# A change to a kernel

A Trainium2 kernel in raw Bass. Each change is traced through the code before it is run; then its result is given, and at the end why.

## The inputs

The reference program's inputs, by name, type and shape:

~~~text
L0_attn_x: float32 [2, 1024, 256]
L0_attn_slope_rate: float32 [16, 1, 1]
L0_attn_W_qkvu: float32 [1024, 256]
L0_attn_W_out: float32 [256, 256]
L0_ffn_wg: float32 [8, 256]
L0_ffn_sh_gate: float32 [512, 256]
L0_ffn_sh_up: float32 [512, 256]
L0_ffn_sh_down: float32 [256, 512]
L0_ffn_ex_gate: float32 [8, 512, 256]
L0_ffn_ex_up: float32 [8, 512, 256]
L0_ffn_ex_down: float32 [8, 256, 512]
L0_c: float32 [2, 256]
L0_wmod: float32 [256, 1536]
~~~

## The kernel

This version passes the check below. Parts that the changes do not touch are left out, as marked.

~~~python
import numpy as np
from contextlib import ExitStack
import concourse.bass as bass
from concourse import mybir
P = 128
B, S, D = 2, 1024, 256
KD = D // P
NH, DH = 16, 16
HP = P // DH
NT = B * S // P
NC = S // P
NE, FF, NSH = 8, 512, 8
KF = FF // P
TOP = 2
PIECE = KD * FF
NPIECE = 3
SLOT = 2 * NPIECE * PIECE
SECOND_DOWN = 3 * SLOT
HOMES = [x * SLOT + (2 * PIECE if x >= 3 else 0) for x in range(NE)]
FIRST_HOME = HOMES[-1] + SLOT
SHARED_AT = NE * SLOT + 4 * NH * P
NG = TOP * NT + NE - 1
ROW = 2 * D
LN_EPS, RMS_EPS = 1e-5, 1e-6
GT = 4
NA = 12
NF = NT + NG
N_IT = NT + 5
GN = GT * P
NV = 2 * (D + DH)
HALF = 2 * (3 * KD * GN) + 2 * GT * NV
RING = (5, 4, 7, 6)
NXG = 4
NXT = 3
PARTS_AT, SCALED_AT = (2, 9, 11, 13), (0, 1, 2, 3)
COPIES = NH + 7
PASSES = ((0, 0), (0, 1), (1, 0))
def build(nc, t):
    f32, bf16, i32, u32, u8 = mybir.dt.float32, mybir.dt.bfloat16, mybir.dt.int32, mybir.dt.uint32, mybir.dt.uint8
    ALU, ACT, AX = mybir.AluOpType, mybir.ActivationFunctionType, mybir.AxisListType
    ctx = ExitStack()
    with ctx:
        def sb(name, shape, dt=f32):
            return ctx.enter_context(nc.sbuf_tensor(name, shape, dt))
        def sem(name):
            return ctx.enter_context(nc.semaphore(name))
        wx = sb("wx", [P, SHARED_AT + SLOT], bf16)
        WX_AT = nc.lookup_mloc("wx").addr
        att = wx[:, 0:SHARED_AT].bitcast(f32)
        at = [0]
        def in_att(n):
            at[0] += n
            return att[:, at[0] - n:at[0]]
# ... lines 54 to 74 left out
        def keep(name):
            return kept[:, kept_at[name]:kept_at[name] + KEPT_PARTS[name]]
# ... lines 77 to 102 left out
        def carve(n, dt=f32):
            words = n if dt == f32 else n // 2
            used[0] += words
            return tmp[:, used[0] - words:used[0]] if dt == f32 else tmp[:, used[0] - words:used[0]].bitcast(dt)
        def two_t():
            return carve(2 * D).rearrange("p (a k n) -> p a k n", a=2, k=KD)
# ... lines 109 to 129 left out
        def at_tmp(word, n, dt=f32):
            return tmp[:, word:word + n] if dt == f32 else tmp[:, word:word + n].bitcast(dt)
        xT = [at_tmp(0, D, bf16), at_tmp(D, D, bf16), w_parts[:, KD * 4 * D - D:].bitcast(bf16)]
        sg = [at_tmp(516, FF), at_tmp(1540, FF)]
        hf = [at_tmp(1028, FF), at_tmp(5128, FF)]
        hs = [at_tmp(2052, FF, bf16), at_tmp(2564, FF, bf16)]
        xg = [at_tmp(w + i * (D + TOP), D + TOP, u32) for w in (3076, 4104) for i in range(2)]
        yb = [at_tmp(3592 + i * D, D) for i in range(2)]
        mark_low = [woutg[:].rearrange("p b k n -> p (b k n)").bitcast(bf16).rearrange("p (n m) -> p n m", n=NT),
                    w_parts[:, 0:NT * P // 2].bitcast(bf16).rearrange("p (n m) -> p n m", n=NT)]
# ... lines 140 to 144 left out
        def home(x, q):
            at_ = HOMES[x] + 2 * q * PIECE
            return wx[:, at_:at_ + 2 * PIECE].bitcast(f32)
# ... lines 148 to 151 left out
        def route(n, dt=f32):
            rused[0] += n
            a = rt[:, rused[0] - n:rused[0]]
            return a if dt == f32 else a.bitcast(dt)
        def route3(dt=f32):
            return route(NT * NE, dt).rearrange("p (t e) -> p t e", t=NT)
# ... lines 158 to 175 left out
        key, rank = route(NE), route(NE)
        ahead, turn_of = (route(NE * NE).rearrange("p (a b) -> p a b", a=NE) for _ in range(2))
        tiles_ahead = rest.rearrange("p t e -> p (t e)")[:, 0:NE * NE].rearrange("p (a b) -> p a b", a=NE)
        order_f = route(NE + 1)
        assert rused[0] <= KD * 4 * D - D
        order = sb("order", [1, NE + 1], i32)
        slot_of = sb("slot_of", [1, NG], i32)
        src_i = sb("src_i", [P, NG], u32)
        ustrict = sb("ustrict", [P, P], bf16)
        onesb = sb("onesb", [P, P], bf16)
        ps = ctx.enter_context(nc.psum_tensor("ps", [P, 8, 512], f32))
        def half(bank, at, n=P):
            return ps[:, bank, at:at + n]
        names = ("decay_tables_loaded lag_loaded ident_loaded u_weights_loaded decay_zeros decay_row_made decay_stored decay_loaded "
                 "idle_zeroed c_exp c_one c_inverse qkvu_loaded wout_loaded c_loaded tables_loaded wmod_cols_loaded wmod_rows_loaded "
                 "values_zeroed late_values_zeroed first_whole first_u_taken tables_made c_silu eps_set decays_made key_decay_made "
                 "woutg_made mod_cols mod_products mod_rows_taken mod_rows_stored mod_rows mod_sign mod_size mod_small "
                 "ln1_stats ln1_moments ln1_root ln1_inverse ln1_shift ln1_rows ln1_turned inputs_high part_low "
                 "projected u_taken v_taken qk_whole qk_high qkvu_high qkvu_low "
                 "q_masked q_summed q_decayed k_turned k_decayed scores weighted values_added "
                 "kv_product state_made state_masked state_decayed squares y_gated "
                 "out_product rms_root rms_inverse x1_made ln2_stats ln2_moments ln2_root ln2_inverse "
                 "ln2_shift ln2_rows h2_scaled h2_made h2_high h2_low h2_turned h2_taken logit_product "
                 "logits_taken counts_loaded expert_high expert_low "
                 "shared_loaded down_loaded shared_high shared_low routing routing_exp ranks rows_found "
                 "low_marked tile_marked marks_weighted gate_product "
                 "up_product gate_silu inner_made inner_high inner_low "
                 "weight_made down_product shared_taken result_made gate_difference gate_made x1_stored weights_stored rows_added "
                 "second_scaled shared_scaled x1_added base_stored last_taken last_loaded last_summed out_stored").split()
        s = {n: sem("s_" + n) for n in names}
        s_xg = [sem(f"s_xg{i}") for i in range(NXG)]
        s_turned = [sem(f"s_turned{i}") for i in range(NXT)]
        s_x = [sem(f"s_xin{g}") for g in range(NT // GT)]
        s_rows = [sem(f"s_rows{i}") for i in range(NT // 4)]
        s_ld = [sem(f"s_ld{q}") for q in range(NPIECE)]
        TURN_BANKS = ((0, 1), (2, 3))
        KT_BANK, OUT_BANK, O_BANK, H_BANK = 5, 4, 6, 7
        GATE_BANKS, UP_BANKS, DOWN_BANKS, FREE_BANK = (1, 3), (2, 5), (6, 4), 7
        block = ctx.enter_context(nc.Block())
        def wait(eng, name, value):
            if not isinstance(value, int) or value > 0:
                eng.wait_ge(s[name] if isinstance(name, str) else name, value)
        def token_group(i):
            return i // B + NT // GT // B * (i % B)
        def tile_of(n):
            c, b = n // B, n % B
            return c + NC * b, b, B * (c // GT) + b, c % GT
        def group_start(n):
            return (n // B) % GT == 0
        WHOLE = {}
        for kind, i in (("h", 0), ("h", 1), ("qk", 0), ("h", 2), ("qk", 1), ("h", 3), ("qk", 2), ("qk", 3)):
            for j in range(KD if kind == "h" else 2 * KD):
                WHOLE[kind, i, j] = len(WHOLE)
        def low_of(kind, i, j):
            return WHOLE[kind, i, j] + 1
        def zeros_beside(x, par):
            at_ = (DH, D)[par]
            return vz[x][:, :, at_:at_ + D].rearrange("p t (g z) -> p t g z", z=2 * DH)[:, :, :, 0:DH]
        def mine(n, last=NT):
            return 0 <= n < last
        NSTATE = NT - B
        def attention_over(e):
            e.wait_ge(s["logits_taken"], NT)
            e.wait_ge(s["h2_low"], NT)
            e.wait_ge(s["h2_high"], NT)
            e.wait_ge(s["h2_turned"], NT)
            e.wait_ge(s["x1_made"], NT)
        FIRST_RANK = 4
        def routed(f):
            return NA <= f < NA + NG
        def shared_of(f):
            return f if f < NA else f - NG
        def is_tile(f):
            return 0 <= f < NF
        def down_free(e, f):
            if routed(f - 2):
                wait(e, "result_made", f - 1 - NA)
            elif f - 2 < NA:
                wait(e, "shared_taken", f - 1)
            else:
                wait(e, "last_taken", shared_of(f - 2) + 1 - NA)
        def weights(part, low):
            return low * NPIECE * PIECE + part * PIECE
        def shared_part(whole_, at_):
            return whole_, wx[:, at_[0]:at_[0] + PIECE], wx[:, at_[1]:at_[1] + PIECE]
        def both_halves(c):
            return early_rows.rearrange("p (b c d) -> p b c d", b=B, d=D)[:, :, c:c + 2].rearrange("p b c d -> p b (c d)")
        SHARED_PARTS = [shared_part(both_halves(NC - 4), [SHARED_AT + weights(2, a) for a in range(2)]),
# ... lines 264 to 266 left out
        SHARED_PARTS_AT = PARTS_AT
        PIECES_AT = {NA - 4 + q: ((0, q),) for q in range(NPIECE)}
        PIECES_AT.update({NA - 1 + 4 * (x - 1) + q: ((x, q),) for x in range(1, NE) for q in range(NPIECE)})
        ROUTING_AT = {4: 13, 5: 2, 6: 6, 7: 7, 8: 5, 9: 5, 10: 4}
        EARLY_PICKS = 6
        RANK_AT, MARK_AT, FIND_AT, EXP_AT = 4, 6, 9, 5
        RT_PICKED, RT_BEHIND, RT_PLACED, RT_WEIGHTS, RT_ORDER, RT_COLUMNS, RT_SLOTS, RT_FLAGS = 23, 24, 36, 41, 47, 52, 57, 59
        @block.sync
        def _(e):
            xin = t["x"].rearrange("(t p) d -> p t d", p=P)
            def load_x(i):
                g = token_group(i)
                e.dma_start(xres[:, GT * g:GT * (g + 1), :], xin[:, GT * g:GT * (g + 1), :]).then_inc(s_x[i], 16)
# ... lines 280 to 320 left out
            def turn_rows(f):
                if routed(f):
                    j = f - NA
                    e.wait_ge(s_xg[j % NXG], 16 * (j // NXG + 1))
                    rows = xg[j % NXG][:, 0:D].bitcast(bf16)
                else:
                    g = shared_of(f)
                    e.wait_ge(s["h2_high"], g + 1)
                    e.wait_ge(s["h2_low"], g + 1)
                    rows = h2s[:, tile_of(g)[0]]
                wait(e, "up_product", f - NXT + 1)
                e.dma_start_transpose(xT[f % NXT].rearrange("p (m n) -> p m n", n=P), rows).then_inc(s_turned[f % NXT], 16)
            def load_expert(n, x):
                for q in range(NPIECE):
                    wait(e, s_ld[q], 16 * n)
                    e.dma_start(home(x, q), t["wexp"][x, :, q, :]).then_inc(s_ld[q], 16)
# ... lines 337 to 348 left out
                load_expert(x - 1, x)
                if x > 3:
                    turn_rows(x - 1)
            e.wait_ge(s["shared_low"], len(SHARED_PARTS))
            load_expert(NE - 1, 0)
            turn_rows(NE - 1)
            turn_rows(NE)
            out_of = t["out"][0:B * S, :].rearrange("(t p) d -> p t d", p=P)
            last_of = [slice(NA // B + NC * b, NC + NC * b) for b in range(B)]
            e.wait_ge(s["x1_made"], NT)
            for b in range(B):
                e.dma_start(out_of[:, last_of[b], :], xres[:, last_of[b], :]).then_inc(s["x1_stored"], 16)
            e.dma_start(t["out"][B * S:B * S + P, :], xres[:, 0, :]).then_inc(s["x1_stored"], 16)
            turn_rows(NE + 1)
            turn_rows(NE + 2)
            e.wait_ge(s["routing"], RT_WEIGHTS)
            e.dma_start(t["h2rows"][:, D:].rearrange("(t p) d -> p t d", p=P), w12.bitcast(u32)).then_inc(s["weights_stored"], 16)
            turn_rows(NE + 3)
            turned_behind = {NA - 6: (0,), NA - 5: (1,), NA - 4: (2, 3), NA - 3: (4,), NA - 1: (5,)}
            for g in range(NA):
                tile = tile_of(g)[0]
                e.wait_ge(s["x1_added"], g + 1)
                e.dma_start(out_of[:, tile, :], shared_out[:, tile]).then_inc(s["base_stored"], 16)
                for j in turned_behind.get(g, ()):
                    turn_rows(NA + j)
            for f in range(NA + 6, NF):
                turn_rows(f)
            e.wait_ge(s["rows_added"], 16 * NG)
            e.wait_ge(s["weight_made"], NG)
            e.wait_ge(s["result_made"], NG)
            for b in range(B):
                e.dma_start(last_sums[:, b::B], out_of[:, last_of[b], :]).then_inc(s["last_loaded"], 16)
            for i in range(NT - NA):
                e.wait_ge(s["last_summed"], i + 1)
                e.dma_start(out_of[:, tile_of(NA + i)[0], :], last_sums[:, i]).then_inc(s["out_stored"], 16)
            e.wait_ge(s["x1_stored"], 16 * (B + 1))
            e.wait_ge(s["base_stored"], 16 * NA)
            e.wait_ge(s["out_stored"], 16 * (NT - NA))
        @block.gpsimd
        def _(e):
            for par in range(2):
                e.memset(zeros_beside(0, par), 0.0).then_inc(s["values_zeroed"], 1)
            e.wait_ge(s["mod_rows"], 16)
            e.wait_ge(s["wout_loaded"], 16)
            e.wait_ge(s["scores"], 2)
            for b in range(B):
                e.tensor_tensor(woutg[:, b], wout, modr[:, b, 0:1, :].to_broadcast([P, KD, D]), ALU.mult).then_inc(s["woutg_made"], 1)
            def step_attention(n):
                h, w = n - 4, n - 1
                if mine(h):
                    p, b = h % 2, h % B
                    wait(e, "ln2_rows", h + 1)
                    e.tensor_tensor(xn2[:, p], xn2[:, p], modr[:, b, 2], ALU.mult).then_inc(s["h2_scaled"], 1)
                    wait(e, "h2_scaled", h + 1)
                    wait(e, "h2_turned", h - 1)
# ... lines 404 to 425 left out
                    e.tensor_tensor(h2s[:, tile, D:2 * D], h2[:, h % 2], h2s[:, tile, 0:D], ALU.subtract).then_inc(s["h2_low"], 1)
            def scale_down(b, part):
                if b == 1:
                    e.wait_ge(s["shared_scaled"], part + 1)
                elif part == 0:
                    e.wait_ge(s["down_loaded"], 16 * 2)
                else:
                    e.wait_ge(s["woutg_made"], B)
                e.tensor_tensor((first_down, raw_down)[b][part].rearrange("p (k n) -> p k n", n=D), raw_down[part].rearrange("p (k n) -> p k n", n=D),
                                modr[:, b, 3:4, :].to_broadcast([P, KF // 2, D]), ALU.mult).then_inc(s[("shared_scaled", "second_scaled")[b]], 1)
            for n in range(N_IT):
                step_attention(n)
                if n in SCALED_AT:
                    scale_down(SCALED_AT.index(n) // 2, SCALED_AT.index(n) % 2)
            e.wait_ge(s["second_scaled"], 2)
            e.tensor_tensor(modr[:, 1, 3], modr[:, 1, 3], modr[:, 0, 3], ALU.subtract).then_inc(s["gate_difference"], 1)
            def gather(j):
                if j < NXG + 2:
                    wait(e, "weight_made", j - NXG + 1)
                    if j >= NXG:
                        f = NA + j - NXG
                        e.wait_ge(s_turned[f % NXT], 16 * (f // NXT + 1))
                else:
                    e.wait_ge(s["result_made"], j - NXG - 1)
                e.indirect_dma_start(xg[j % NXG], None, t["h2rows"],
                                     bass.IndirectOffsetOnAxis(ap=src_i[:, j:j + 1], axis=0)).then_inc(s_xg[j % NXG], 16)
            def add_rows(j):
                wait(e, "rows_added", 16 * j)
                if j + NXG + 2 >= NG:
                    e.wait_ge(s["result_made"], j + 1)
                e.indirect_dma_start(t["out"], bass.IndirectOffsetOnAxis(ap=dst_i[:, j:j + 1], axis=0),
                                     yb[(NA + j) % 2], None, compute_op=ALU.add).then_inc(s["rows_added"], 16)
            def add_x1(g):
                tile = tile_of(g)[0]
                e.wait_ge(s["shared_taken"], g + 1)
                e.wait_ge(s["x1_made"], g + 1)
                e.tensor_tensor(shared_out[:, tile], shared_out[:, tile], xres[:, tile], ALU.add).then_inc(s["x1_added"], 1)
            for g in range(NA - 5):
                add_x1(g)
            e.wait_ge(s["rows_found"], 1)
            for i in range(NT // 4):
                e.wait_ge(s_rows[i], 64)
            e.wait_ge(s["weights_stored"], 16)
            gather(0)
            gather(1)
            add_x1(NA - 5)
            gather(2)
            gather(3)
            add_x1(NA - 4)
            add_x1(NA - 3)
            for j in range(NXG, NG + NXG):
                if j < NG:
                    gather(j)
                if j - NXG < 2:
                    add_x1(NA - 2 + j - NXG)
                if j == NXG + 2:
                    e.wait_ge(s["rows_found"], 2)
                    e.wait_ge(s["x1_stored"], 16 * (B + 1))
                    e.wait_ge(s["base_stored"], 16 * NA)
                if j >= NXG + 2:
# ... lines 486 to 489 left out
        def _(e):
# ... lines 491 to 500 left out
            def ln1_root(groups):
                for i in groups:
                    wait(e, "ln1_moments", GT * (i + 1))
                    e.activation(rs1[:, 0, GT * i:GT * (i + 1)], mv1[:, GT * i:GT * (i + 1), 1], ACT.Sqrt, bias=epst[:, 0:1]).then_inc(s["ln1_root"], 1)
            def weights_high(c):
                part = slice((3, 2, 0, 1)[c] * D, (3, 2, 0, 1)[c] * D + D)
                e.wait_ge(s["qkvu_loaded" if c else "u_weights_loaded"], 16)
                e.activation(w_hl[:, 0, :, part], wqkvu[:, :, part], ACT.Copy).then_inc(s["qkvu_high"], 1)
            def fill_whole(kind, i, j, src, func, **scaled):
                at_ = WHOLE[kind, i, j]
                wait(e, "part_low", at_ - 3)
                return e.activation(whole[:, at_ % 4], src, func, **scaled)
            def inputs(i):
                b = i % B
                e.wait_ge(s["ln1_turned"], GT * (i + 1))
                e.wait_ge(s["mod_cols"], 1)
                for k in range(KD):
                    src = ps[:, TURN_BANKS[i % 2][k], :]
                    scaled = dict(scale=modc[:, 1, k, b:b + 1], bias=modc[:, 0, k, b:b + 1])
                    fill_whole("h", i, k, src, ACT.Identity, **scaled).then_inc(s["inputs_high"], 1)
                    e.activation(h_hl[:, i, 0, k, :], src, ACT.Identity, **scaled).then_inc(s["inputs_high"], 1)
            def first_inputs():
                e.wait_ge(s["ln1_turned"], GT)
                e.wait_ge(s["mod_cols"], 1)
                for k in range(KD):
                    wait(e, "first_whole", k)
                    e.activation(h_hl[:, 0, 0, k, :], ps[:, TURN_BANKS[0][k], :], ACT.Identity, scale=modc[:, 1, k, 0:1],
                                 bias=modc[:, 0, k, 0:1]).then_inc(s["inputs_high"], 2)
            def take_first_u():
                for x in range(KD):
                    e.wait_ge(s["projected"], x + 1)
                    e.activation(ufeat[0][:, 0, x, :], ps[:, RING[x], :], ACT.Copy).then_inc(s["first_u_taken"], 1)
            def take_values(i):
                e.wait_ge(s[("values_zeroed", "late_values_zeroed")[i // 2]], 2)
                for x in range(2):
                    e.wait_ge(s["projected"], 8 * i + 2 + x + 1)
                    for y in range(2):
                        plain = vz[i // 2][:, GT * (i % 2) + 2 * x + y].rearrange("p (r z) -> p r z", r=2)[:, :, 0:D].rearrange(
                            "p r (g z) -> p g r z", g=8)[:, :, :, 0:DH]
                        e.activation(plain, half(RING[(8 * i + 2 + x) % 4], y * D, D).rearrange("p (g r z) -> p g r z", g=8, r=2),
                                     ACT.Copy).then_inc(s["v_taken"], 1)
            def queries_keys(i):
                for j in range(2 * KD):
                    e.wait_ge(s["projected"], 8 * i + 4 + j + 1)
                    src = ps[:, RING[(8 * i + 4 + j) % 4], :]
                    fill_whole("qk", i, j, src, ACT.Silu).then_inc(s["qk_whole"], 1)
                    dst = (q_hl, k_hl)[j // KD][i // 2][:, i % 2, 0, j % KD, :]
                    e.activation(dst, src, ACT.Silu).then_inc(s["qk_high"], 1)
            def mask_queries(n):
                _, b, i, j = tile_of(n)
                if group_start(n):
                    wait(e, "qk_high", 2 * KD * i + KD)
                    wait(e, "part_low", low_of("qk", i, KD - 1))
                if n == 0:
                    e.wait_ge(s["ln1_turned"], NT)
                wait(e, "scores", n - 1)
                for r in range(2):
                    e.activation(qz[:, n % 2, :, :, r, :], q_hl[i // 2][:, i % 2, :, :, j * P:(j + 1) * P], ACT.Copy,
                                 scale=parcol[:, r:r + 1]).then_inc(s["q_masked"], 1)
            def step_attention(n):
# ... lines 561 to 600 left out
                if n in SHARED_PARTS_AT:
# ... lines 602 to 604 left out
                    elif n == SHARED_PARTS_AT[1]:
                        e.wait_ge(s["second_scaled"], 2)
                        e.wait_ge(s["values_added"], NT // 2)
                        e.wait_ge(s["kv_product"], NT // 2)
                    else:
                        e.wait_ge(s["shared_loaded"], 16 * 2)
                    if n < SHARED_PARTS_AT[2]:
                        high, whole_ = (a_.rearrange("p (b n) -> p b n", b=B) if len(a_.shape) == 2 else a_ for a_ in (high, whole_))
                    e.activation(high, whole_, ACT.Copy).then_inc(s["shared_high"], 1)
                if mine(l):
# ... lines 615 to 619 left out
            def split_high(x, q):
                if q == 0:
                    if x == 0:
                        e.wait_ge(s["routing"], RT_ORDER)
                    loaded_at[x] = e.value_load(order[0:1, x + 1:x + 2], min_val=0, max_val=HOMES[-1])
                wait(e, "expert_low", NPIECE * x)
                e.wait_ge(s_ld[q], 16 * NE)
                to = loaded_at[x - 1] if x else FIRST_HOME
                e.activation(wx[:, bass.ds(to + weights(q, 0), PIECE)] if x else wx[:, to + weights(q, 0):to + weights(q, 0) + PIECE],
                             wx[:, bass.ds(loaded_at[x] + 2 * q * PIECE, 2 * PIECE)].bitcast(f32), ACT.Copy).then_inc(s["expert_high"], 1)
            def mark_places():
                e.wait_ge(s["tile_marked"], 1)
                e.activation(marked[:, :, 1], mark_tile, ACT.Copy, scale=dest_parts[:, 1, 0:1]).then_inc(s["marks_weighted"], 1)
            def take_shared(f):
                if is_tile(f) and not routed(f) and f < NF - 2:
                    g = shared_of(f)
                    wait(e, "down_product", f + 1)
                    e.wait_ge(s_rows[g // 4], 64)
                    e.activation(shared_out[:, tile_of(g)[0]], half(DOWN_BANKS[f % 2], 0, D), ACT.Copy).then_inc(
                        s["shared_taken" if f < NA else "last_taken"], 1)
            def make_weight(f):
                if is_tile(f) and routed(f):
                    j = f - NA
                    e.wait_ge(s_xg[j % NXG], 16 * (j // NXG + 1))
                    if j == 0:
                        e.wait_ge(s["routing"], RT_COLUMNS + 4)
                    w = xg[j % NXG][:, D:].bitcast(f32)
                    e.activation(slot_w[:, j:j + 1], w[:, 1:2], ACT.Identity, scale=second[:, j:j + 1],
                                 bias=w[:, 0:1]).then_inc(s["weight_made"], 1)
            def middle(f):
                if is_tile(f):
# ... lines 651 to 658 left out
                    wait(e, "inner_made", f + 1)
                    wait(e, "down_product", f - 1)
                    if f == 1:
                        e.wait_ge(s["out_product"], NT)
                    e.activation(hs[p][:, 0:FF], hf[p], ACT.Copy).then_inc(s["inner_high"], 1)
            def softmax():
                e.wait_ge(s["routing"], RT_BEHIND)
                e.activation(e2, behind, ACT.Exp).then_inc(s["routing_exp"], 1)
                e.activation(silu_back[:], epst[:, 0:1], ACT.Silu)
# ... lines 668 to 704 left out
        def _(e):
# ... lines 706 to 711 left out
            e.wait_ge(s["c_exp"], 1)
            e.tensor_scalar(cs[:], cs[:], 1.0, None, ALU.add).then_inc(s["c_one"], 1)
            e.wait_ge(s["c_one"], 1)
            e.reciprocal(cs[:], cs[:]).then_inc(s["c_inverse"], 1)
# ... lines 716 to 718 left out
            def tables():
                e.wait_ge(s["ident_loaded"], 16)
                e.wait_ge(s["tables_loaded"], 16)
                e.wait_ge(s["lag_loaded"], 16)
                e.tensor_copy(identb[:], ident[:]).then_inc(s["tables_made"], 1)
                e.tensor_copy(onesb[:], ones[:]).then_inc(s["tables_made"], 1)
                e.tensor_scalar(ustrict[:], lag, 1.0, None, ALU.is_ge).then_inc(s["tables_made"], 1)
            def moments(i):
                g = token_group(i)
                e.wait_ge(s_x[i], 16)
                for j in range(GT):
                    e.bn_stats(st1[:, GT * i + j, :], xres[:, GT * g + j, :]).then_inc(s["ln1_stats"], 1)
                e.wait_ge(s["ln1_stats"], GT * (i + 1))
                for j in range(GT):
                    e.bn_aggr(mv1[:, GT * i + j, :], st1[:, GT * i + j, :]).then_inc(s["ln1_moments"], 1)
# ... lines 734 to 747 left out
            def first_inputs():
                e.wait_ge(s["mod_cols"], 1)
                e.wait_ge(s["ln1_turned"], GT)
                for k in (1, 0):
                    wait(e, "inputs_high", 2 * (1 - k))
                    e.tensor_scalar(whole[:, WHOLE["h", 0, k]], ps[:, TURN_BANKS[0][k], :], modc[:, 1, k, 0:1], modc[:, 0, k, 0:1],
                                    ALU.mult, ALU.add).then_inc(s["first_whole"], 1)
                e.wait_ge(s["first_whole"], KD)
            def inputs_low(i):
                for k in range(KD):
                    e.wait_ge(s["inputs_high"], 2 * (KD * i + k + 1))
                    e.tensor_tensor(h_hl[:, i, 1, k, :], whole[:, WHOLE["h", i, k] % 4], h_hl[:, i, 0, k, :], ALU.subtract).then_inc(s["part_low"], 1)
            def take_u(i, parts=range(KD)):
                for x in parts:
                    e.wait_ge(s["projected"], 8 * i + x + 1)
                    if i == 2:
                        e.wait_ge(s["qkvu_low"], 4)
                    e.tensor_copy(ufeat[i // 2][:, i % 2, x, :], ps[:, RING[(8 * i + x) % 4], :]).then_inc(s["u_taken"], 1)
            def queries_keys_low(i, parts=range(2 * KD)):
                for j in parts:
                    e.wait_ge(s["qk_high"], 2 * KD * i + j + 1)
                    e.wait_ge(s["qk_whole"], 2 * KD * i + j + 1)
                    hl = (q_hl, k_hl)[j // KD][i // 2]
                    e.tensor_tensor(hl[:, i % 2, 1, j % KD, :], whole[:, WHOLE["qk", i, j] % 4],
                                    hl[:, i % 2, 0, j % KD, :], ALU.subtract).then_inc(s["part_low"], 1)
            def weights_low(c):
                part = slice((3, 2, 0, 1)[c] * D, (3, 2, 0, 1)[c] * D + D)
                e.wait_ge(s["qkvu_high"], c + 1)
                e.tensor_tensor(w_hl[:, 1, :, part], wqkvu[:, :, part], w_hl[:, 0, :, part], ALU.subtract).then_inc(s["qkvu_low"], 1)
            def mod_rows():
                e.wait_ge(s["mod_products"], 2)
                e.wait_ge(s["decay_stored"], 16)
                for a in range(2):
                    rows, signed, plain = at_rows[a], (0, 1)[a], (1, 0)[a]
                    src = ps[rows, 2 + a, :].rearrange("p (c n) -> p c n", c=2)
                    e.tensor_scalar(modrow[rows, plain], src[:, plain], float(a), None, ALU.add).then_inc(s["mod_small"], 1)
                    e.tensor_scalar(sgn[rows], src[:, signed], 0.0, 2.0, ALU.is_ge, ALU.mult).then_inc(s["mod_sign"], 1)
                for a in range(2):
# ... lines 786 to 790 left out
                for a in range(2):
                    rows = at_rows[a]
                    e.wait_ge(s["mod_rows_taken"], a + 1)
                    e.tensor_scalar(mag[rows], mag[rows], 0.25, None, ALU.max).then_inc(s["mod_size"], 1)
                for a in range(2):
                    rows, signed = at_rows[a], (0, 1)[a]
# ... lines 797 to 799 left out
            def decay_scores(n):
                wait(e, "scores", n + 1)
                wait(e, "values_added", n - 1)
                if n == 0:
                    e.wait_ge(s["decay_loaded"], 16 * NH)
                e.tensor_tensor(weighted[n % 2], ps[:, 0:4, :].rearrange("p j n -> p (j n)"),
                                decay.rearrange("p s n -> p (s n)"), ALU.mult).then_inc(s["weighted"], 1)
            loaded_at = {}
            def split_low(x, q):
                if q == 0:
                    e.wait_ge(s["routing"], RT_ORDER)
                    loaded_at[x] = e.value_load(order[0:1, x + 1:x + 2], min_val=0, max_val=HOMES[-1])
                e.wait_ge(s["expert_high"], NPIECE * x + q + 1)
                to = loaded_at[x - 1] if x else FIRST_HOME
                part = [wx[:, bass.ds(to + weights(q, a), PIECE)] if x else wx[:, to + weights(q, a):to + weights(q, a) + PIECE] for a in range(2)]
                e.tensor_tensor(part[1], wx[:, bass.ds(loaded_at[x] + 2 * q * PIECE, 2 * PIECE)].bitcast(f32), part[0],
                                ALU.subtract).then_inc(s["expert_low"], 1)
# ... lines 817 to 820 left out
            e.tensor_copy(modc[:, 0], pm[:, 0])
            e.tensor_scalar(modc[:, 1], pm[:, 1], 1.0, None, ALU.add).then_inc(s["mod_cols"], 1)
            weights_low(0)
            first_inputs()
# ... lines 825 to 849 left out
            def step_attention(n):
# ... lines 851 to 879 left out
                if mine(n, NSTATE):
# ... lines 881 to 883 left out
                    if n < B:
                        e.tensor_copy(state[:, b], new).then_inc(s["state_made"], 1)
                    else:
                        wait(e, "state_masked", n - 1)
                        wait(e, "state_decayed", KD * (n - 1))
# ... lines 889 to 905 left out
            def link(ins):
                ins.then_inc(s["routing"], 1)
                count[0] += 1
                e.wait_ge(s["routing"], count[0])
            def of_steps(a, first, last):
                return a.rearrange("p (b c) e -> p b c e" if len(a.shape) == 3 else "p (b c) -> p b c", b=B)[:, :, first:last]
            def picks(first, last):
                shape = [P, B, last - first, NE]
                logits, rest_, eq_, pick_, m1, m2 = (of_steps(a, first, last) for a in (logit[:], rest, eq, pick, m12[:, 0], m12[:, 1]))
                revb = rev.unsqueeze(1).unsqueeze(1).to_broadcast(shape)
                def first_largest(values, largest, mark, onehot):
                    largest, mark = of_steps(largest, first, last), of_steps(mark, first, last)
                    yield link(e.tensor_reduce(largest, values, AX.X, ALU.max))
                    yield link(e.tensor_tensor(eq_, values, largest.unsqueeze(3).to_broadcast(shape), ALU.is_equal))
                    yield link(e.tensor_tensor(pick_, eq_, revb, ALU.mult))
                    yield link(e.tensor_reduce(mark, pick_, AX.X, ALU.max))
                    yield link(e.tensor_tensor(onehot, revb, mark.unsqueeze(3).to_broadcast(shape), ALU.is_equal))
# ... lines 923 to 925 left out
            def routing():
# ... lines 927 to 933 left out
                counts = half(FREE_BANK, NT * NE, NE)
                yield link(e.tensor_scalar(left, counts, float(P - 1), None, ALU.add))
                yield link(e.tensor_scalar(tiles, left, -P, None, ALU.bitwise_and))
                yield link(e.tensor_tensor(key, tiles, rev, ALU.add))
                yield link(e.tensor_tensor(ahead, key.unsqueeze(1).to_broadcast([P, NE, NE]),
# ... lines 939 to 945 left out
                yield link(e.tensor_copy(slots_i, slots))
                yield link(e.tensor_scalar(first, slots_i, -P, None, ALU.bitwise_and))
                yield link(e.tensor_tensor(place, slots, first, ALU.subtract))
                assert count[0] == RT_PLACED
# ... lines 950 to 954 left out
                def marks_low(c):
                    return e.tensor_tensor(mark_low[c], iota.unsqueeze(1).to_broadcast([P, NT, P]),
                                           place[:, c * NT:(c + 1) * NT].unsqueeze(2).to_broadcast([P, NT, P]),
                                           ALU.is_equal).then_inc(s["low_marked"], 1)
                yield marks_low(0)
                e.wait_ge(s["routing_exp"], 1)
                yield link(e.tensor_scalar(den, e2, 1.0, None, ALU.add))
                yield link(e.reciprocal(w1, den))
                yield link(e.tensor_tensor(e2, e2, w1, ALU.mult))
# ... lines 964 to 975 left out
                yield link(e.tensor_tensor(tiles_end, base, tiles, ALU.add))
                yield link(e.tensor_scalar(passed, tiles_end, tile_col, None, ALU.is_le))
                yield link(e.tensor_reduce(rank_of, passed, AX.X, ALU.add))
                yield link(e.scalar_tensor_tensor(out=home_of, in0=eidx, scalar=rank_of, in1=order_f[:, 0:NE], op0=ALU.is_equal, op1=ALU.mult))
# ... lines 980 to 986 left out
                yield link(e.scalar_tensor_tensor(out=place_i, in0=dest, scalar=-float(P), in1=empty, op0=ALU.add, op1=ALU.add))
                yield e.tensor_scalar(src_i[:], place_i, B * S - 1, None, ALU.bitwise_and).then_inc(s["rows_found"], 1)
                yield link(e.tensor_scalar(second, place_i, B * S, None, ALU.is_ge))
                e.wait_ge(s["ranks"], 3)
                yield link(e.tensor_scalar(slot_of[:], half(FREE_BANK, P, NG)[0:1], 2.0, None, ALU.mult))
                assert count[0] == RT_SLOTS
                yield link(e.tensor_scalar(none_i, place_i, TOP * B * S, 1, ALU.bitwise_and, ALU.logical_shift_right))
                yield e.tensor_tensor(dst_i, none_i, src_i[:], ALU.add).then_inc(s["rows_found"], 1)
                yield link(e.tensor_scalar(batch, src_i[:], S, None, ALU.is_ge))
                assert count[0] == RT_FLAGS
            def make_inner(f):
                if is_tile(f):
                    p = f % 2
                    wait(e, "up_product", f + 1)
                    wait(e, "gate_silu", f + 1)
                    e.tensor_tensor(hf[p], ps[:, UP_BANKS[p], :], sg[p], ALU.mult).then_inc(s["inner_made"], 1)
            def inner_low(f):
                if is_tile(f):
                    q = f % 2
                    wait(e, "inner_high", f + 1)
                    e.tensor_tensor(hs[q][:, FF:2 * FF], hf[q], hs[q][:, 0:FF], ALU.subtract).then_inc(s["inner_low"], 1)
            def make_gate(f):
                if is_tile(f) and routed(f):
                    j = f - NA
                    wait(e, "result_made", j - 1)
                    if j == 0:
                        e.wait_ge(s["gate_difference"], 1)
                    e.scalar_tensor_tensor(out=gates[f % 2], in0=modr[:, 1, 3], scalar=batch[:, j:j + 1], in1=modr[:, 0, 3],
                                           op0=ALU.mult, op1=ALU.add).then_inc(s["gate_made"], 1)
            def take_result(f):
                if is_tile(f) and routed(f):
                    j = f - NA
                    wait(e, "down_product", f + 1)
                    wait(e, "rows_added", 16 * (j - 1))
                    wait(e, "gate_made", j + 1)
                    wait(e, "weight_made", j + 1)
                    e.scalar_tensor_tensor(out=yb[f % 2], in0=half(DOWN_BANKS[f % 2], 0, D), scalar=slot_w[:, j:j + 1], in1=gates[f % 2],
                                           op0=ALU.mult, op1=ALU.mult).then_inc(s["result_made"], 1)
            def sum_last(f):
                i = f - NA - NG
                e.wait_ge(s["last_loaded"], 16 * B)
                if f < NF - 2:
                    e.wait_ge(s["last_taken"], i + 1)
                    result = shared_out[:, tile_of(NA + i)[0]]
                else:
                    wait(e, "down_product", f + 1)
                    result = half(DOWN_BANKS[f % 2], 0, D)
                e.tensor_tensor(last_sums[:, i], result, last_sums[:, i], ALU.add).then_inc(s["last_summed"], 1)
            todo = routing()
            for n in range(N_IT):
                step_attention(n)
                if n >= NT:
                    make_inner(n - NT - 2)
                    inner_low(n - NT - 2)
                if n == NT + 1:
                    wait(e, "logits_taken", B * EARLY_PICKS)
                    for _ in range(5):
                        next(todo)
                if n == NT + 2:
                    for _ in range(6):
                        next(todo)
# ... lines 1048 to 1069 left out
        def _(e):
            def keep_busy(times):
                for _ in range(times):
                    e.matmul(ps[:, 3, :], idle_operand[:, 0:P], idle_operand, start=True, stop=True)
# ... lines 1074 to 1083 left out
            def turn(i):
                for j in range(GT):
                    n = GT * i + j
                    e.wait_ge(s["ln1_rows"], n + 1)
                    wait(e, "inputs_high", 2 * KD * (i - 1))
                    for k in range(KD):
                        ins = e.transpose(half(TURN_BANKS[i % 2][k], j * P), xn[:, n % (2 * GT), k * P:(k + 1) * P], ident[:])
                    ins.then_inc(s["ln1_turned"], 1)
# ... lines 1092 to 1094 left out
            def mod_rows():
                e.wait_ge(s["wmod_rows_loaded"], 16)
                e.wait_ge(s["inputs_high"], 2 * KD * NT // GT)
                for kk in range(KD):
                    for a in range(2):
                        ins = e.matmul(ps[at_rows[a], 2 + a, :], cs[:, kk, :], wmod[:, kk, 2 * D + 512 * a:2 * D + 512 * (a + 1)],
                                       start=kk == 0, stop=kk == KD - 1)
                ins.then_inc(s["mod_products"], 1)
            def bank_free(i, x):
                if x < 4:
                    wait(e, "qk_high", 2 * KD * (i - 1) + x + 1)
                elif x < 6:
                    wait(e, "u_taken" if i else "first_u_taken", KD * max(i - 1, 0) + x - 3)
                else:
                    wait(e, "v_taken", GT * i + 2 * (x - 5))
                if i == 0 and x == 1:
                    e.wait_ge(s["mod_cols"], 1)
            def project(i, x):
# ... lines 1113 to 1117 left out
                if x in (2, 3):
                    for y in range(2):
                        tile = slice((2 * (x - 2) + y) * P, (2 * (x - 2) + y + 1) * P)
                        for n in range(3 * KD):
                            kk, (a, w) = n // 3, PASSES[n % 3]
                            ins = e.matmul(half(bank, y * D, D), h_hl[:, i, a, kk, tile], w_hl[:, w, kk, 2 * D:3 * D],
                                           start=n == 0, stop=n == 3 * KD - 1)
                else:
                    col = (3 * D, 3 * D + P, None, None, 0, P, D, D + P)[x]
                    steps = [(kk, *PASSES[n]) for kk in range(KD) for n in range(3)]
                    if x == 0:
                        steps.sort(key=lambda at_: at_[1])
                    for n, (kk, a, w) in enumerate(steps):
                        if x == 0 and w == 0:
                            if a == 0:
                                e.wait_ge(s["inputs_high"], 2 * (KD * i + kk + 1))
                            else:
                                e.wait_ge(s["part_low"], low_of("h", i, kk))
                        ins = e.matmul(ps[:, bank, :], w_hl[:, w, kk, col:col + P], h_hl[:, i, a, kk, :],
# ... lines 1137 to 1171 left out
            TURN_BEHIND = {(0, 3): 1, (1, 1): 2, (1, 5): 3}
# ... lines 1173 to 1206 left out
            def turn_h2(h):
                wait(e, "h2_made", h + 1)
                wait(e, "logits_taken", h)
                for k in range(KD):
                    ins = e.transpose(half(H_BANK, k * P), h2[:, h % 2, k * P:(k + 1) * P], ident[:])
                ins.then_inc(s["h2_turned"], 1)
# ... lines 1213 to 1225 left out
            def logits(h):
                wait(e, "h2_taken", h + 1)
                for k in range(KD):
                    ins = e.matmul(half(H_BANK, D), h2T[:, h % 2, k, :], wg[:, k, :], start=k == 0, stop=k == KD - 1)
                ins.then_inc(s["logit_product"], 1)
# ... lines 1231 to 1258 left out
            def load_place(f):
                j = f - NA
                if j < FIRST_RANK:
                    slots_at[f] = FIRST_HOME
                    return
                if j == FIRST_RANK:
                    e.wait_ge(s["routing"], RT_SLOTS)
                e.reg_load(slot_reg, slot_of[0:1, j:j + 1])
                slots_at[f] = e.snap(slot_reg, min_val=0, max_val=2 * FIRST_HOME, guaranteed_mod_val=0, out_of_modulus=2 * PIECE)
            def weight(at_, off, n):
                if isinstance(at_, int):
                    return wx[:, at_ + off:at_ + off + n]
                return bytes_of[:, bass.ds(at_ + 2 * off, 2 * n)].bitcast(bf16)
            def addresses(at_, offs):
                if not isinstance(at_, int):
                    for off in offs:
                        e.compute_val(at_ + (2 * off + WX_AT))
            LAST_COLUMN = P - 1
            def gate_or_up(f, part):
                p = f % 2
                at_ = slots_at[f] if routed(f) else SHARED_AT
                e.wait_ge(s_turned[f % NXT], 16 * (f // NXT + 1))
                name, free = (("gate_product", "gate_silu"), ("up_product", "inner_made"))[part]
# ... lines 1282 to 1294 left out
            def down(f):
                p = f % 2
                at_ = slots_at.pop(f) if routed(f) else SHARED_AT
                wait(e, "inner_low", f + 1)
                if f == NA:
# ... lines 1300 to 1302 left out
                for n in range(3 * KF):
# ... lines 1304 to 1307 left out
                    ins = e.matmul(half(DOWN_BANKS[p], 0, D), hs[p][:, (KF * a + k) * P:(KF * a + k + 1) * P],
                                   wx[:, off:off + D] if second else weight(at_, weights(2, w) + k * D, D),
                                   start=n == 0, stop=n == 3 * KF - 1)
                ins.then_inc(s["down_product"], 1)
            def step(f):
                if is_tile(f):
# ... lines 1314 to 1325 left out
            def rank():
                e.wait_ge(s["routing"], RT_PICKED)
                e.matmul(half(FREE_BANK, 0, NT * NE), ustrict[:], picked, start=True, stop=False, skip_group_check=True)
                for k in range(1, NT):
                    e.matmul(half(FREE_BANK, k * NE, (NT - k) * NE), onesb[:], picked[:, 0:(NT - k) * NE],
                             start=False, stop=False, skip_group_check=True)
                for k in range(NT):
                    ins = e.matmul(half(FREE_BANK, NT * NE, NE), onesb[:], picked[:, k * NE:(k + 1) * NE],
                                   start=False, stop=k == NT - 1, skip_group_check=True)
                ins.then_inc(s["ranks"], 1)
            def turn_table():
                e.wait_ge(s["routing"], RT_COLUMNS)
                e.wait_ge(s["rows_found"], 1)
                e.matmul(half(FREE_BANK, P)[0:1, 0:NG], of_tile, ident[:, 0:NG], start=True, stop=True).then_inc(s["ranks"], 1)
            def find_rows():
                e.wait_ge(s["marks_weighted"], 2)
                for m in range(TOP * NT):
                    c, n = m // NT, m % NT
                    if n == 0:
                        e.wait_ge(s["low_marked"], c + 1)
                    ins = e.matmul(half(FREE_BANK, 0, 2 * NG), mark_low[c][:, n], marked[:, m].rearrange("p a j -> p (a j)"),
                                   start=m == 0, stop=m == TOP * NT - 1)
                ins.then_inc(s["ranks"], 1)
# ... lines 1349 to 1380 left out
KEPT_PARTS = dict(ident=P, ones=P, headm=KD * P, wg=KD * P, rev=NE, parcol=2, iota=P, tile_at=NG, tile_col=1, dest_parts=2 * TOP * NT, eidx=NE, eslot=NE)
KEPT = sum(KEPT_PARTS.values())
def constants():
    f = np.float32
    m = np.arange(P)
    same = (m[:, None] // DH == m[None, :] // DH).astype(f)
    return dict(
        lag=np.maximum(m[None, :] - m[:, None], 0).astype(f),
        minus=np.concatenate([np.tile(-np.arange(P + 1), (P, 1)), (m + 1 - P)[:, None]], 1).astype(f),
        headm=np.concatenate([same] * KD, 1),
        ident=np.eye(P, dtype=f),
        ones=np.ones((P, P), f),
        rev=np.tile(NE - np.arange(NE), (P, 1)).astype(f),
        parcol=(m[:, None] // DH % 2 == np.arange(2)[None, :]).astype(f),
        spare=np.broadcast_to(TOP * B * S + P + m[:, None], (P, NG)).astype(f),
        iota=np.tile(m, (P, 1)).astype(f),
        eidx=np.tile(np.arange(NE), (P, 1)).astype(f),
        eslot=np.tile(HOMES, (P, 1)).astype(f),
        tile_at=np.tile(P * np.arange(NG), (P, 1)).astype(f),
        tile_col=P * m[:, None].astype(f),
        dest_parts=np.concatenate([np.broadcast_to(np.arange(TOP * NT)[None, :] + 1, (P, TOP * NT)), np.broadcast_to(m[:, None], (P, TOP * NT))], 1).astype(f),
    )
def layout(i):
    def rows(w):
        return np.ascontiguousarray(w.reshape(-1, P, w.shape[-1]).transpose(1, 0, 2))
# ... lines 1406 to 1428 left out
def kernel(**inputs):
# ... lines 1430 to 1433 left out
    t = {n: nc.dram_tensor("in_" + n, a.shape, mybir.dt.from_np(a.dtype), kind="ExternalInput").ap()
         for n, a in arrays.items()}
    t["h2rows"] = nc.dram_tensor("h2rows", [B * S, D + TOP], mybir.dt.uint32).ap()
    t["decay_rows"] = nc.dram_tensor("decay_rows", [COPIES, NH, 2 * P], mybir.dt.float32).ap()
    t["mod"] = nc.dram_tensor("mod_rows", [B, 4 * D], mybir.dt.float32).ap()
    t["out"] = nc.dram_tensor("out", [B * S + P, D], mybir.dt.float32, kind="ExternalOutput").ap()
# ... lines 1440 to 1443 left out
~~~

## The check

Each version is built for the chip and then run in the instruction-level simulator with its race detector on. The run must end, and the outputs must be finite and agree with the reference within bounds. A version can fail by a data race, a semaphore race, a deadlock, NaN or inf, wrong values, a read of memory that it has not written, or a refusal by the build. The simulator fills memory that was never written with NaN and refuses most reads of bytes that still belong to an earlier tile. The race detector takes semaphore waits and drains, with what follows from them, as order. Queue order serves between TensorE's matmuls and transposes, except in the row-tile case below; on another engine it does not order a compute instruction's write after an earlier compute instruction's read, whatever the distance. It also counts as data races, when nothing orders them, two engines on one PSUM bank and 32-partition quadrant, reads included; two matmuls from different row tiles of one tiling mode into one bank and quadrant; and two Pool instructions in which different Q7 cores both read or both write the same 16 partitions, the cores being counted from each operand's start partition. A wait on an engine's compute instruction covers its earlier compute instructions. Most reads of SBUF or PSUM bytes last written under another tensor's name are refused, padding included.

## Change 1, to the kernel above

~~~diff
--- before.py
+++ after.py
@@ -200,10 +200,11 @@
                  "shared_loaded down_loaded shared_high shared_low routing routing_exp ranks rows_found "
                  "low_marked tile_marked marks_weighted gate_product "
                  "up_product gate_silu inner_made inner_high inner_low "
-                 "weight_made down_product shared_taken result_made gate_difference gate_made x1_stored weights_stored rows_added "
+                 "weight_made down_product shared_taken result_made gate_difference gate_made x1_stored weights_stored "
                  "second_scaled shared_scaled x1_added base_stored last_taken last_loaded last_summed out_stored").split()
         s = {n: sem("s_" + n) for n in names}
         s_xg = [sem(f"s_xg{i}") for i in range(NXG)]
+        s_added = [sem(f"s_added{i}") for i in range(2)]
         s_turned = [sem(f"s_turned{i}") for i in range(NXT)]
         s_x = [sem(f"s_xin{g}") for g in range(NT // GT)]
         s_rows = [sem(f"s_rows{i}") for i in range(NT // 4)]
@@ -373,7 +374,8 @@
                     turn_rows(NA + j)
             for f in range(NA + 6, NF):
                 turn_rows(f)
-            e.wait_ge(s["rows_added"], 16 * NG)
+            e.wait_ge(s_added[0], 16 * (NG + 1 >> 1))
+            e.wait_ge(s_added[1], 16 * (NG >> 1))
             e.wait_ge(s["weight_made"], NG)
             e.wait_ge(s["result_made"], NG)
             for b in range(B):
@@ -450,11 +452,13 @@
                 e.indirect_dma_start(xg[j % NXG], None, t["h2rows"],
                                      bass.IndirectOffsetOnAxis(ap=src_i[:, j:j + 1], axis=0)).then_inc(s_xg[j % NXG], 16)
             def add_rows(j):
-                wait(e, "rows_added", 16 * j)
+                wait(e, s_added[j % 2], 16 * (j // 2))
+                if j > 3:
+                    wait(e, s_added[(j + 1) % 2], 16 * ((j + 1) // 2))
                 if j + NXG + 2 >= NG:
                     e.wait_ge(s["result_made"], j + 1)
                 e.indirect_dma_start(t["out"], bass.IndirectOffsetOnAxis(ap=dst_i[:, j:j + 1], axis=0),
-                                     yb[(NA + j) % 2], None, compute_op=ALU.add).then_inc(s["rows_added"], 16)
+                                     yb[(NA + j) % 2], None, compute_op=ALU.add).then_inc(s_added[j % 2], 16)
             def add_x1(g):
                 tile = tile_of(g)[0]
                 e.wait_ge(s["shared_taken"], g + 1)
@@ -1017,7 +1021,7 @@
                 if is_tile(f) and routed(f):
                     j = f - NA
                     wait(e, "down_product", f + 1)
-                    wait(e, "rows_added", 16 * (j - 1))
+                    wait(e, s_added[j % 2], 16 * (j // 2))
                     wait(e, "gate_made", j + 1)
                     wait(e, "weight_made", j + 1)
                     e.scalar_tensor_tensor(out=yb[f % 2], in0=half(DOWN_BANKS[f % 2], 0, D), scalar=slot_w[:, j:j + 1], in1=gates[f % 2],
~~~

### Trace

1. The hunks in order.
   - Names: `rows_added` leaves the name list, and the list `s_added` of two semaphores joins.
   - Sync: the final wait `16 * NG` on one semaphore becomes two waits, `16 * (NG + 1 >> 1)` and `16 * (NG >> 1)`.
   - Pool `add_rows`: waits on its own parity at `16 * (j // 2)`, then on the other parity only under `if j > 3`, and increments `s_added[j % 2]`. It touches `yb`, `dst_i` and DRAM `out`.
   - Vector `take_result`: the wait before rewriting `yb[f % 2]` becomes `s_added[j % 2]` at `16 * (j // 2)`.

2. Names and operands. `wait` has `s[name] if isinstance(name, str) else name`, so a semaphore object is accepted, and value 0 emits nothing. Every printed use of `rows_added` is replaced: the sync tail, `add_rows`'s wait and increment, and `take_result`. The names plus the lists come to about 140 semaphores, below the 256 on the core, of which some are reserved. No tensor, shape or engine operand changes. This closes.

3. Final counts. NG = 2*16 + 8 - 1 = 39. Python binds `+` above `>>`, so the first wait is 16*(40 >> 1) = 320 and the second 16*(39 >> 1) = 304. Even j from 0 to 38 are 20 adds, giving 320. Odd j from 1 to 37 are 19 adds, giving 304. Both waits are reachable and cover all 39 adds, so the loads of `out_of` into `last_sums` come after every add.

4. Can two DMAs in flight share one semaphore?
   - j = 0: own wait 0, skipped. j = 1: own wait 0, skipped.
   - j = 2: `s_added[0]` >= 16, so add 0 has landed.
   - j = 3: `s_added[1]` >= 16, so add 1 has landed.
   - j = 20: `s_added[0]` >= 160. Even adds 0 to 18 are ten, so all have landed.
   - j = 38: `s_added[0]` >= 304. Even adds 0 to 36 are nineteen.
   
   Each semaphore has at most one add in flight, and every threshold needs the full 16 of the last earlier add. The Trainium skill, page on DMA, warns that two in-flight DMAs on one semaphore can fill each other's count. The split by parity keeps that from arising, and no threshold can be met by partial increments of a later add.

5. The other parity for j > 3.
   - j = 4: `s_added[1]` >= 16*(5 // 2) = 32, adds 1 and 3.
   - j = 5: `s_added[0]` >= 16*3 = 48, adds 0, 2 and 4.
   - j = 38: `s_added[1]` >= 16*19 = 304, adds 1 to 37.
   
   From add 4 on, every earlier add has landed, as before. The relaxed pairs are 0 with 1, 1 with 2 and 2 with 3. Add 3 waits for add 1. Add 0 was waited for before add 2 was issued, and add 3 is issued after that on the same engine, so 0 and 3 are ordered too.

6. Is `yb` safe? `yb[(NA + j) % 2]` with NA = 12 is `yb[j % 2]`, and `take_result` writes `yb[f % 2]` with f = NA + j, the same buffer. The last reader of it is add j-2. `take_result` at j = 2 waits `s_added[0]` >= 16, at j = 3 `s_added[1]` >= 16, and at j = 38 `s_added[0]` >= 304. Each is exactly add j-2 landed. At j = 1 nothing has read `yb[1]` as a routed result. The write after read closes on `wait(e, s_added[j % 2], 16 * (j // 2))`.

7. Does each add still follow its result? For `add_rows(j)` with j + 6 >= 39 the wait `result_made` >= j + 1 stays. For smaller j, `gather(j + 6)` on the same Pool queue waits `result_made` >= j + 1 before the DMA is issued. The call of `add_rows` stands in lines left out (486 to 489), and the diff does not touch it.

8. Could this deadlock? `take_result(j)` needs add j-2, which needs result j-2 and adds before it. `gather(j + 6)` needs result j. Every edge goes back to a smaller index, and the new waits need no more adds than the old ones. This closes.

9. The main question: can adds 0 to 3 meet on a row of `out`? The DMA page of the Trainium skill says an accumulating DMA beside another access of the same bytes loses an update, unless the earlier semaphore is waited for. Which rows do tiles 0 to 3 name?
   - `tiles` is each count rounded up to 128 and `key` adds the `rev` tie breaker. The PE takes `slots_at[f] = FIRST_HOME` for `j < FIRST_RANK`, which is 4, so the first four tiles belong to one expert, the first in rank.
   - There are 2*2048 = 4096 assignments over 8 experts, so the largest count is at least 512 and the first expert has at least four tiles.
   - A token's two picks are different experts, so one expert holds a token at most once. Tiles 0 to 3 hold 512 distinct tokens at most.

10. Padding rows in those tiles? An empty place gives TOP*B*S + m, hence `src_i` = m and `dst_i` = 2048 + m, the same spare row for partition m in every tile. Two overlapping adds with padding on the same partition would collide. If the largest rounded count is 512, the largest count is 512 and all eight counts are exactly 512, so tile 3 is full. If it is 640 or more, the first expert has over 512 rows and tiles 0 to 3 are full. Padding can therefore first occur at tile 4, which waits for all earlier adds. No row is shared among adds 0 to 3.

11. The ranking steps are partly left out, but the printed `FIRST_RANK` use depends on the same ordering. What remains is how finely the race detector sees an indirect write: by the rows named, the adds are disjoint; by the whole of `out`, adds 0 and 1 would count as unordered. The Trainium skill does not say. The check's wording, accesses to the same memory, supports the rows named.

12. Other accesses of `out`: the x1 and base stores are awaited at `j == NXG + 2`, before the first add, and the last loads follow step 3's waits. Nothing else rested on the serial order.

13. Weighing. The riskiest new access is add 1 running beside add 0 on `out`. It closes on the four full tiles of a single expert, with `if j > 3` restoring the full order where experts or padding may meet. Semaphore counts and `yb` reuse close exactly. The forecast is a pass, with a residual risk of a race report if indirect destinations are taken as the whole tensor.

Verdict before the run: it passes the check (chance of passing: 77 in 100).

### Result

The version passed the check.

## Why change 1 passed

A near version failed with a semaphore race:

~~~text
SemaphoreRace: DVE (I-3441) waits for semaphore $212 s_rows_added >= 16, which can be met by Pool (I-694) (incremented it to 16) and also by Pool (I-701) (incremented it to 32): on hardware the wait may pass after either.
~~~

From that version to this one:

~~~diff
--- before.py
+++ after.py
@@ -201,8 +201,9 @@
                  "low_marked tile_marked marks_weighted gate_product "
                  "up_product gate_silu inner_made inner_high inner_low "
-                 "weight_made down_product shared_taken result_made gate_difference gate_made x1_stored weights_stored rows_added "
+                 "weight_made down_product shared_taken result_made gate_difference gate_made x1_stored weights_stored "
                  "second_scaled shared_scaled x1_added base_stored last_taken last_loaded last_summed out_stored").split()
         s = {n: sem("s_" + n) for n in names}
         s_xg = [sem(f"s_xg{i}") for i in range(NXG)]
+        s_added = [sem(f"s_added{i}") for i in range(2)]
         s_turned = [sem(f"s_turned{i}") for i in range(NXT)]
         s_x = [sem(f"s_xin{g}") for g in range(NT // GT)]
@@ -374,5 +375,6 @@
             for f in range(NA + 6, NF):
                 turn_rows(f)
-            e.wait_ge(s["rows_added"], 16 * NG)
+            e.wait_ge(s_added[0], 16 * (NG + 1 >> 1))
+            e.wait_ge(s_added[1], 16 * (NG >> 1))
             e.wait_ge(s["weight_made"], NG)
             e.wait_ge(s["result_made"], NG)
@@ -451,9 +453,11 @@
                                      bass.IndirectOffsetOnAxis(ap=src_i[:, j:j + 1], axis=0)).then_inc(s_xg[j % NXG], 16)
             def add_rows(j):
-                wait(e, "rows_added", 16 * (j - 1 if j < 4 else j))
+                wait(e, s_added[j % 2], 16 * (j // 2))
+                if j > 3:
+                    wait(e, s_added[(j + 1) % 2], 16 * ((j + 1) // 2))
                 if j + NXG + 2 >= NG:
                     e.wait_ge(s["result_made"], j + 1)
                 e.indirect_dma_start(t["out"], bass.IndirectOffsetOnAxis(ap=dst_i[:, j:j + 1], axis=0),
-                                     yb[(NA + j) % 2], None, compute_op=ALU.add).then_inc(s["rows_added"], 16)
+                                     yb[(NA + j) % 2], None, compute_op=ALU.add).then_inc(s_added[j % 2], 16)
             def add_x1(g):
                 tile = tile_of(g)[0]
@@ -1018,5 +1022,5 @@
                     j = f - NA
                     wait(e, "down_product", f + 1)
-                    wait(e, "rows_added", 16 * (j - 1))
+                    wait(e, s_added[j % 2], 16 * (j // 2))
                     wait(e, "gate_made", j + 1)
                     wait(e, "weight_made", j + 1)
~~~

The change lets neighbouring adds overlap: add 1 starts without waiting for add 0. The easiest thing to break is the meaning of a completion count.

The near version had the same relaxation, `16 * (j - 1 if j < 4 else j)`, on one `rows_added`. Adds 0 and 1 then had no wait on each other, and `take_result` at j = 2 waited for `16 * (j - 1)` = 16. The message says DVE's wait for 16 can be met by Pool I-694 (to 16) or Pool I-701 (to 32). Only `add_rows` increments `rows_added`, by 16 each time, so these are adds 0 and 1. The DMA page states the same rule: two DMAs in flight on one semaphore can fill each other's count. The kernel before the change avoided it with `wait(e, "rows_added", 16 * j)`, which serialised the adds.

Here `wait(e, s_added[j % 2], 16 * (j // 2))` keeps one add in flight per semaphore. `take_result` uses the same expression, so 16 at j = 2 means add 0 alone, the last reader of `yb[0]`.

The overlapping adds also need distinct rows of `out`. The first four tiles use `FIRST_HOME`, one expert, and a token meets an expert once. With 4096 picks over 8 experts, an expert of largest rounded size fills four tiles. The comparison that ranks it first is left out. From j = 4 `if j > 3` restores full order.

On a chip. No chip run of this version is shown, and a pass in the simulator leaves that open.

The trace in hindsight. Step 4 decided it: each semaphore has at most one add in flight, which is what the near version lacked; step 6 ties the same count to `yb`. Recounting gives 39 adds, final waits 320 and 304, about 140 semaphores (120 names plus 20), and thresholds 32, 48 and 304. Step 11 leans on a wording, accesses to the same memory, that the printed check does not contain. The pass settles for this checker the doubt in step 11: adds 0 and 1 on `out` were not reported as a race. It does not show whether the detector looks at the rows named. Steps 9 and 10 lean on the ranking comparison, which is left out, and step 7 on the left-out call of `add_rows`.

To carry over. When serial DMAs are allowed to overlap, check that each increment a wait does not count is ordered after that wait or after the increments it counts, for which one DMA in flight per semaphore is enough, and that every consumer's threshold moves with the split; for accumulating DMAs, check also that the overlapping ones share no destination row, padding rows included.
